# Turning the pairwise sums with Vector-engine transposes that read PSUM directly, without the SBUF staging copies and their semaphores

A Trainium2 kernel in raw Bass, reviewed for correctness before it was run.

## The reference

~~~python
import numpy as np
import jax
import jax.numpy as jnp
def _softmax(x, axis=-1):
    return jax.nn.softmax(x, axis=axis)
def _gelu(x):
    return jax.nn.gelu(x, approximate=True)
def _silu(x):
    return jax.nn.silu(x)
def _sigmoid(x):
    return jax.nn.sigmoid(x)
def _layernorm(x, axis=-1, eps=1e-05):
    m = jnp.mean(x, axis=axis, keepdims=True)
    v = jnp.var(x, axis=axis, keepdims=True)
    return (x - m) / jnp.sqrt(v + eps)
def _scatter_add(tgt, idx, src, axis=0):
    return tgt.at[idx].add(src)
def _segment_sum(src, seg, n):
    return jax.ops.segment_sum(src, seg, n)
kernel_name = 'mk_rec_standalone_d1_rec_r8_6c65bb'
def setup_inputs(seed: int=0):
    np.random.seed(seed)
    _w = jnp.asarray
    def _rec_inputs():
        import jax
        import jax.numpy as jnp
        _rk = jax.random.key(seed)
        r_dense_x = -0.00338568 + 1.0005 * jax.random.normal(jax.random.fold_in(_rk, 1), (512, 13), jnp.float32)
        r_cat_idx = jnp.stack([jax.random.randint(jax.random.fold_in(jax.random.fold_in(_rk, 2), 0), (512,), 2, 12500, jnp.int32), jax.random.randint(jax.random.fold_in(jax.random.fold_in(_rk, 2), 1), (512,), 1, 99999, jnp.int32), jax.random.randint(jax.random.fold_in(jax.random.fold_in(_rk, 2), 2), (512,), 0, 12500, jnp.int32), jax.random.randint(jax.random.fold_in(jax.random.fold_in(_rk, 2), 3), (512,), 5, 12500, jnp.int32), jax.random.randint(jax.random.fold_in(jax.random.fold_in(_rk, 2), 4), (512,), 20, 99993, jnp.int32), jax.random.randint(jax.random.fold_in(jax.random.fold_in(_rk, 2), 5), (512,), 0, 99993, jnp.int32), jax.random.randint(jax.random.fold_in(jax.random.fold_in(_rk, 2), 6), (512,), 2, 99999, jnp.int32), jax.random.randint(jax.random.fold_in(jax.random.fold_in(_rk, 2), 7), (512,), 2, 99995, jnp.int32), jax.random.randint(jax.random.fold_in(jax.random.fold_in(_rk, 2), 8), (512,), 0, 99999, jnp.int32), jax.random.randint(jax.random.fold_in(jax.random.fold_in(_rk, 2), 9), (512,), 2, 99986, jnp.int32), jax.random.randint(jax.random.fold_in(jax.random.fold_in(_rk, 2), 10), (512,), 4, 99999, jnp.int32), jax.random.randint(jax.random.fold_in(jax.random.fold_in(_rk, 2), 11), (512,), 15, 99999, jnp.int32), jax.random.randint(jax.random.fold_in(jax.random.fold_in(_rk, 2), 12), (512,), 0, 99989, jnp.int32), jax.random.randint(jax.random.fold_in(jax.random.fold_in(_rk, 2), 13), (512,), 5, 99990, jnp.int32), jax.random.randint(jax.random.fold_in(jax.random.fold_in(_rk, 2), 14), (512,), 2, 99996, jnp.int32), jax.random.randint(jax.random.fold_in(jax.random.fold_in(_rk, 2), 15), (512,), 3, 99994, jnp.int32), jax.random.randint(jax.random.fold_in(jax.random.fold_in(_rk, 2), 16), (512,), 0, 99998, jnp.int32), jax.random.randint(jax.random.fold_in(jax.random.fold_in(_rk, 2), 17), (512,), 13, 99998, jnp.int32), jax.random.randint(jax.random.fold_in(jax.random.fold_in(_rk, 2), 18), (512,), 10, 12498, jnp.int32), jax.random.randint(jax.random.fold_in(jax.random.fold_in(_rk, 2), 19), (512,), 0, 99999, jnp.int32), jax.random.randint(jax.random.fold_in(jax.random.fold_in(_rk, 2), 20), (512,), 0, 99995, jnp.int32), jax.random.randint(jax.random.fold_in(jax.random.fold_in(_rk, 2), 21), (512,), 1, 99998, jnp.int32), jax.random.randint(jax.random.fold_in(jax.random.fold_in(_rk, 2), 22), (512,), 1, 99997, jnp.int32), jax.random.randint(jax.random.fold_in(jax.random.fold_in(_rk, 2), 23), (512,), 2, 99989, jnp.int32), jax.random.randint(jax.random.fold_in(jax.random.fold_in(_rk, 2), 24), (512,), 6, 12500, jnp.int32), jax.random.randint(jax.random.fold_in(jax.random.fold_in(_rk, 2), 25), (512,), 2, 99995, jnp.int32)], axis=1)
        return (r_dense_x, r_cat_idx)
    r_dense_x, r_cat_idx = _rec_inputs()
    def _L0_rec_setup():
        import jax, jax.numpy as jnp
        import numpy as np
        N_CAT, N_CONT, E, VOCAB = (26, 13, 128, 12500)
        B = 2048
        DENSE_DIMS = [512, 256]
        TOP_DIMS = [1024, 1024, 512, 256]
        N_PAIRS = (N_CAT + 1) * N_CAT // 2
        TOP_IN = N_PAIRS + E
        def _dense_params(key, dims):
            Ws, bs, ks = ([], [], jax.random.split(key, len(dims) - 1))
            for i, k in enumerate(ks):
                fan_in, fan_out = (dims[i], dims[i + 1])
                Ws.append(jax.random.normal(k, (fan_in, fan_out), jnp.float32) / np.sqrt(fan_in).astype(np.float32))
                bs.append(jnp.zeros((fan_out,), jnp.float32))
            return (Ws, bs)
        key = jax.random.key(seed)
        k_x, k_i, k_e, k_b, k_t = jax.random.split(key, 5)
        dense_x = jax.random.normal(k_x, (B, N_CONT), jnp.float32)
        cat_idx = jax.random.randint(k_i, (B, N_CAT), 0, VOCAB, jnp.int64)
        emb_table = jax.random.normal(k_e, (N_CAT, VOCAB, E), jnp.float32) * 0.01
        (Wd1, Wd2, Wdf), (bd1, bd2, bdf) = _dense_params(k_b, [N_CONT] + DENSE_DIMS + [E])
        (Wt1, Wt2, Wt3, Wt4, Wo), (bt1, bt2, bt3, bt4, bo) = _dense_params(k_t, [TOP_IN] + TOP_DIMS + [1])
        return dict(dense_x=dense_x, cat_idx=cat_idx, emb_table=emb_table, Wd1=Wd1, bd1=bd1, Wd2=Wd2, bd2=bd2, Wdf=Wdf, bdf=bdf, Wt1=Wt1, bt1=bt1, Wt2=Wt2, bt2=bt2, Wt3=Wt3, bt3=bt3, Wt4=Wt4, bt4=bt4, Wo=Wo, bo=bo)
    _L0_rec_all = _L0_rec_setup()
    _L0_rec_in = {k: v for k, v in _L0_rec_all.items() if k in ('emb_table', 'Wd1', 'bd1', 'Wd2', 'bd2', 'Wdf', 'bdf', 'Wt1', 'bt1', 'Wt2', 'bt2', 'Wt3', 'bt3', 'Wt4', 'bt4', 'Wo', 'bo')}
    del _L0_rec_all
    return {'r_dense_x': r_dense_x, 'r_cat_idx': r_cat_idx, 'L0_rec_emb_table': _L0_rec_in['emb_table'], 'L0_rec_Wd1': _L0_rec_in['Wd1'], 'L0_rec_bd1': _L0_rec_in['bd1'], 'L0_rec_Wd2': _L0_rec_in['Wd2'], 'L0_rec_bd2': _L0_rec_in['bd2'], 'L0_rec_Wdf': _L0_rec_in['Wdf'], 'L0_rec_bdf': _L0_rec_in['bdf'], 'L0_rec_Wt1': _L0_rec_in['Wt1'], 'L0_rec_bt1': _L0_rec_in['bt1'], 'L0_rec_Wt2': _L0_rec_in['Wt2'], 'L0_rec_bt2': _L0_rec_in['bt2'], 'L0_rec_Wt3': _L0_rec_in['Wt3'], 'L0_rec_bt3': _L0_rec_in['bt3'], 'L0_rec_Wt4': _L0_rec_in['Wt4'], 'L0_rec_bt4': _L0_rec_in['bt4'], 'L0_rec_Wo': _L0_rec_in['Wo'], 'L0_rec_bo': _L0_rec_in['bo']}
def reference(r_dense_x, r_cat_idx, L0_rec_emb_table, L0_rec_Wd1, L0_rec_bd1, L0_rec_Wd2, L0_rec_bd2, L0_rec_Wdf, L0_rec_bdf, L0_rec_Wt1, L0_rec_bt1, L0_rec_Wt2, L0_rec_bt2, L0_rec_Wt3, L0_rec_bt3, L0_rec_Wt4, L0_rec_bt4, L0_rec_Wo, L0_rec_bo):
    import jax
    import jax.numpy as jnp
    def _L0_rec_ref(dense_x, cat_idx, emb_table, Wd1, bd1, Wd2, bd2, Wdf, bdf, Wt1, bt1, Wt2, bt2, Wt3, bt3, Wt4, bt4, Wo, bo):
        import jax, jax.numpy as jnp
        import numpy as np
        N_CAT, N_CONT, E, VOCAB = (26, 13, 128, 12500)
        B = 2048
        DENSE_DIMS = [512, 256]
        TOP_DIMS = [1024, 1024, 512, 256]
        N_PAIRS = (N_CAT + 1) * N_CAT // 2
        TOP_IN = N_PAIRS + E
        def _dense_params(key, dims):
            Ws, bs, ks = ([], [], jax.random.split(key, len(dims) - 1))
            for i, k in enumerate(ks):
                fan_in, fan_out = (dims[i], dims[i + 1])
                Ws.append(jax.random.normal(k, (fan_in, fan_out), jnp.float32) / np.sqrt(fan_in).astype(np.float32))
                bs.append(jnp.zeros((fan_out,), jnp.float32))
            return (Ws, bs)
        fm = emb_table[jnp.arange(N_CAT)[None, :], cat_idx]
        h = jax.nn.relu(dense_x @ Wd1 + bd1)
        h = jax.nn.relu(h @ Wd2 + bd2)
        dense = jax.nn.relu(h @ Wdf + bdf)
        Z = jnp.concatenate([fm, dense[:, None, :]], axis=1)
        S = jnp.einsum('bie,bje->bij', Z, Z)
        iu, ju = np.triu_indices(N_CAT + 1, k=1)
        interactions = S[:, iu, ju]
        x = jnp.concatenate([interactions, dense], axis=-1)
        x = jax.nn.relu(x @ Wt1 + bt1)
        x = jax.nn.relu(x @ Wt2 + bt2)
        x = jax.nn.relu(x @ Wt3 + bt3)
        x = jax.nn.relu(x @ Wt4 + bt4)
        return jax.nn.sigmoid(x @ Wo + bo)
    y = _L0_rec_ref(r_dense_x, r_cat_idx, L0_rec_emb_table, L0_rec_Wd1, L0_rec_bd1, L0_rec_Wd2, L0_rec_bd2, L0_rec_Wdf, L0_rec_bdf, L0_rec_Wt1, L0_rec_bt1, L0_rec_Wt2, L0_rec_bt2, L0_rec_Wt3, L0_rec_bt3, L0_rec_Wt4, L0_rec_bt4, L0_rec_Wo, L0_rec_bo)
    return y
_drawn_inputs = setup_inputs
def setup_inputs(seed=0):
    import zlib
    import numpy as np
    out = dict(_drawn_inputs(seed))
    spreads = {'L0_rec_bd1': (0.0, 0.8),
     'L0_rec_bd2': (0.0, 0.8),
     'L0_rec_bdf': (0.0, 0.8),
     'L0_rec_bt1': (0.0, 0.731),
     'L0_rec_bt2': (0.0, 0.285),
     'L0_rec_bt3': (0.0, 0.524),
     'L0_rec_bt4': (0.0, 0.8)}
    factors = {'r_dense_x': 4.758,
     'L0_rec_emb_table': 8.0,
     'L0_rec_Wd1': 5.207,
     'L0_rec_Wd2': 5.439,
     'L0_rec_Wdf': 3.865,
     'L0_rec_Wt1': 4.142,
     'L0_rec_Wt2': 2.74,
     'L0_rec_Wt3': 4.233,
     'L0_rec_Wt4': 3.12,
     'L0_rec_Wo': 4.006}
    for name, (base, spread) in spreads.items():
        noise = np.random.default_rng([zlib.crc32(name.encode()), seed]).standard_normal(out[name].shape)
        drawn = base * np.exp(spread * noise) if base else spread * noise
        out[name] = jnp.asarray(drawn.astype(out[name].dtype))
    for name, factor in factors.items():
        out[name] = (out[name] * factor).astype(out[name].dtype)
    return out
~~~

## The kernel before

This version passed the check below.

~~~python
import concourse.bass as bass
from concourse import mybir
from contextlib import ExitStack
F32 = mybir.dt.float32
F32R = mybir.dt.float32r
I32 = mybir.dt.int32
U32 = mybir.dt.uint32
ALU = mybir.AluOpType
ACT = mybir.ActivationFunctionType
P = 128
N_CAT, N_CONT, E, VOCAB = 26, 13, 128, 12500
BATCH = 512
TILES = BATCH // P
BOT = [N_CONT, 512, 256, E]
NZ = N_CAT + 1
HALF = NZ // 2
PAIRS = NZ * HALF
PAIR_CHUNKS = 3
IC = NZ // PAIR_CHUNKS
PC = IC * HALF
TOP = [PAIRS + E, 1024, 1024, 512, 256]
M1, M2, M3 = (n // P for n in TOP[1:4])
HALF2 = TOP[2] // 2
Q = 4
GROUPS = P // Q
ROUNDS = 4
ROUND = GROUPS // ROUNDS
ZG = 4
Z_GROUPS = [(f, min(ZG, N_CAT - f)) for f in range(0, N_CAT, ZG)]
NG = len(Z_GROUPS)
ACT_ZT, DVE_ZT = 5, 3
RING = 38
PRODUCTS_2, PRODUCTS_3 = 6 * M1, 3 * M2
FEATURES_1 = [{1: [0], 3: [1], 6: [2]}, {0: [0], 1: [1], 4: [2]}, {0: [0], 1: [1], 3: [2], 7: [3]}, {}]
FEATURES_2 = [{10: [3], 32: [4]}, {4: [3], 26: [4], 46: [5]}, {18: [4], 42: [5]}, {}]
FEATURES_3 = [{4: [5], 16: [6]}, {10: [6]}, {2: [6]}, {}]
GRAM_FROM = [PRODUCTS_3] * TILES
TURN_AFTER = 6
SUMS_3 = [0, 0, 0, 0]
RELU_3 = [2, 2, 2, 0]
TURN_2 = PRODUCTS_2 // 2 + 6
SPLIT_LOADS = M1 + M2 // 2
COLS = {}
_at = 0
for _name, _n in (("bd1", 4), ("bd2", 2), ("bdf", 1), ("bt1", M1), ("bo", 1)):
    COLS[_name] = _at
    _at += _n
N_SMALL = _at
ROW2, ROW3, ROW4, ROWO = 0, TOP[2], TOP[2] + TOP[3], TOP[2] + TOP[3] + TOP[4]
N_ROWS = ROWO + TOP[4]
def at_least(engine, sem, n):
    if n > 0:
        engine.wait_ge(sem, n)
def build(nc, x_t, cat_idx, emb, small, rows_in, wd1, wd2, wdf, wt1, wt2, wt3, wt4, out):
    ctx = ExitStack()
    with ctx:
        def sb(name, shape, dt=F32, where=ctx):
            return where.enter_context(nc.sbuf_tensor(name, shape, dt))
        def pb(name, shape, dt=F32):
            return ctx.enter_context(nc.psum_tensor(name, shape, dt))
        def sem(name):
            return ctx.enter_context(nc.semaphore(name))
        w1 = sb("w1", [P, PAIR_CHUNKS, TOP[1]])
        w2h = sb("w2h", [P, M1, TOP[2]], F32R)
        w3h = sb("w3h", [P, M2, TOP[3]], F32R)
        with ExitStack() as whole:
            w2 = sb("w2", [P, M1, TOP[2]], where=whole)
            w3 = sb("w3", [P, M2, TOP[3]], where=whole)
        w2l = sb("w2l", [P, M1, TOP[2]], F32R)
        w3l = sb("w3l", [P, M2, TOP[3]], F32R)
        w4 = sb("w4", [P, M3, TOP[4]])
        sm = sb("sm", [P, N_SMALL])
        bc = sb("bc", [P, N_ROWS])
        rows = sb("rows", [P, RING, E])
        zt = sb("zt", [P, GROUPS, Q, 32])
        s_ij = sb("s_ij", [P, NZ, GROUPS])
        raw = sb("raw", [P, 2, HALF2])
        xt = sb("xt", [P, PAIR_CHUNKS, P])
        dense_t = sb("dense_t", [P, BATCH])
        pre = sb("pre", [P, TILES, M1, P])
        ident = sb("ident", [P, P])
        row_of = sb("row_of", [P, TILES, N_CAT], I32)
        act = sb("act", [P, 2, HALF2])
        a3 = sb("a3", [P, M3, P])
        z4 = sb("z4", [P, 2, TOP[4]])
        logits = sb("logits", [P, TILES])
        probs = sb("probs", [P, TILES])
        table_warm = sb("table_warm", [P, 1])
        with ExitStack() as start:
            xb = sb("xb", [P, NZ + HALF, 32], where=start)
            with ExitStack() as first:
                wdf_sb = sb("wdf_sb", [P, 2, BOT[3]], where=first)
                idx = sb("idx", [P, TILES, N_CAT], I32, where=first)
                idx_clip = sb("idx_clip", [P, TILES, N_CAT], I32, where=first)
                idx_neg = sb("idx_neg", [P, TILES, N_CAT], I32, where=first)
                base = sb("base", [P, TILES, N_CAT], I32, where=first)
            xp = sb("xp", [P, NZ, HALF], where=start)
            sb("gap", [P, 2 * M1 * P - 32 * (NZ + HALF) - PAIRS], where=start)
            w1d = sb("w1d", [P, TOP[1]], where=start)
            wd2_sb = sb("wd2_sb", [P, 4, BOT[2]], where=start)
        a1h = sb("a1h", [P, M1, P], F32R)
        a1l = sb("a1l", [P, M1, P], F32R)
        a2h = sb("a2h", [P, M2, P], F32R)
        a2l = sb("a2l", [P, M2, P], F32R)
        xc = act[:, 0, :][0:N_CONT, :]
        wd1_sb = a3[:].rearrange("p a b -> p (a b)")[0:N_CONT, :]
        flat_pre = pre[:].rearrange("p t m b -> p (t m b)")
        h1 = flat_pre[:, 0:4 * BATCH].rearrange("p (m b) -> p m b", m=4)
        h2 = flat_pre[:, 4 * BATCH:6 * BATCH].rearrange("p (m b) -> p m b", m=2)
        tp = pb("tp", [P, 2, 512])
        gp = pb("gp", [P, 4, 512])
        mp = pb("mp", [P, 2, 512])
        idx_in = sem("idx_in")
        bottom_in = sem("bottom_in")
        small_in = sem("small_in")
        wd2_in = sem("wd2_in")
        w1d_in = sem("w1d_in")
        w1_in = [sem(f"w1_in{c}") for c in range(PAIR_CHUNKS)]
        w4_in = sem("w4_in")
        rows_sem = sem("rows_sem")
        w_in = [sem(f"w_in{n}") for n in range(SPLIT_LOADS)]
        base_made = sem("base_made")
        ident_made = sem("ident_made")
        zeroed = sem("zeroed")
        idx_step = sem("idx_step")
        gathered = [[sem(f"gathered{p}_{g}") for g in range(NG)] for p in range(2)]
        bot_ready = sem("bot_ready")
        bot_out = sem("bot_out")
        pre_ready = sem("pre_ready")
        pre_out = sem("pre_out")
        w_hi = sem("w_hi")
        w_lo = sem("w_lo")
        ft_ready = sem("ft_ready")
        zt_act = sem("zt_act")
        zt_dve = sem("zt_dve")
        gram_ready = sem("gram_ready")
        ex_act = sem("ex_act")
        ex_dve = sem("ex_dve")
        xb_ready = sem("xb_ready")
        xp_act = sem("xp_act")
        xp_dve = sem("xp_dve")
        pairs_ready = sem("pairs_ready")
        xt_ready = sem("xt_ready")
        l1_ready = sem("l1_ready")
        l1_out = sem("l1_out")
        a1_hi = sem("a1_hi")
        a1_lo = sem("a1_lo")
        l2_ready = sem("l2_ready")
        a2_hi = sem("a2_hi")
        a2_lo = sem("a2_lo")
        l3_ready = sem("l3_ready")
        raw_ready = sem("raw_ready")
        turned = sem("turned")
        a3_ready = sem("a3_ready")
        l4_ready = sem("l4_ready")
        z4_ready = sem("z4_ready")
        logits_ready = sem("logits_ready")
        probs_ready = sem("probs_ready")
        out_done = sem("out_done")
        def bias(name, m):
            return sm[:, COLS[name] + m:COLS[name] + m + 1]
        def blocks(r):
            return gp[:, r, 0:ROUND * NZ].rearrange("p (g j) -> p g j", g=ROUND)
        def sums(r):
            return s_ij[:, :, ROUND * r:ROUND * (r + 1)].rearrange("p j g -> p g j")
        def pairs_of(i0, n):
            flat = xb[:].rearrange("p a b -> p (a b)")
            return bass.AP(tensor=flat.tensor, offset=flat.offset + 33 * i0 + 32, ap=[list(flat.ap[0]), [33, n], [32, HALF]])
        def zt_features(g):
            f0, nf = Z_GROUPS[g]
            order = "p g q f -> p q g f" if g % 2 == 0 else "p g q f -> p f q g"
            return zt[:, :, :, f0:f0 + nf].rearrange(order)
        def transposed(g):
            nf = Z_GROUPS[g][1]
            order = "p (f q g) -> p q g f" if g % 2 == 0 else "p (f q g) -> p f q g"
            return gp[:, g % 4, 0:nf * P].rearrange(order, f=nf, q=Q)
        def turned_bank(t, h):
            return gp[:, 0, :] if t == TILES - 1 and h == 3 else tp[:, h % 2, :]
        def split_weights(n):
            if n < M1:
                return [w[:, n, :] for w in (w2, w2h, w2l)]
            k = 2 * (n - M1)
            return [w[:, k:k + 2, :].rearrange("p k n -> p (k n)") for w in (w3, w3h, w3l)]
        block = ctx.enter_context(nc.Block())
        @block.sync
        def _(sp):
            sp.dma_start(idx[:], cat_idx.rearrange("(t p) c -> p t c", p=P)).then_inc(idx_in, 16)
            sp.dma_start(wd1_sb[:], wd1).then_inc(bottom_in, 16)
            sp.dma_start(xc[:], x_t).then_inc(bottom_in, 16)
            sp.dma_start(sm[:], small).then_inc(small_in, 16)
            sp.dma_start(wd2_sb[:], wd2.rearrange("(k p) n -> p k n", p=P)).then_inc(wd2_in, 16)
            sp.wait_ge(idx_step, 4)
            sp.dma_start(wdf_sb[:], wdf.rearrange("(k p) n -> p k n", p=P)).then_inc(wd2_in, 16)
            def load_to_split(n):
                dst = split_weights(n)[0]
                if n < M1:
                    src = wt2[n * P:(n + 1) * P, :]
                else:
                    k = 2 * (n - M1)
                    src = wt3[k * P:(k + 2) * P, :].rearrange("(k p) n -> p k n", p=P)
                    dst = dst.rearrange("p (k n) -> p k n", k=2)
                sp.dma_start(dst, src).then_inc(w_in[n], 16)
            load_to_split(0)
            sp.dma_start(w1d[:], wt1[PAIRS:PAIRS + E, :]).then_inc(w1d_in, 16)
            for n in range(1, M1):
                if n >= 3:
                    sp.wait_ge(w_in[n - 2], 16)
                load_to_split(n)
            for c in range(PAIR_CHUNKS):
                if c < 2:
                    sp.wait_ge(w_in[M1 - 2 + c], 16)
                else:
                    sp.wait_ge(w1_in[0], 16)
                sp.dma_start(w1[0:PC, c, :], wt1[c * PC:(c + 1) * PC, :]).then_inc(w1_in[c], 16)
            for n in range(M1, SPLIT_LOADS):
                sp.wait_ge(w1_in[2] if n < M1 + 2 else w_in[n - 2], 16)
                load_to_split(n)
            sp.dma_start(w4[:], wt4.rearrange("(k p) n -> p k n", p=P)).then_inc(w4_in, 16)
            sp.dma_start(bc[:], bass.AP(tensor=rows_in.tensor, offset=rows_in.offset, ap=[[0, P], [1, N_ROWS]])).then_inc(rows_sem, 16)
            for t in range(TILES):
                sp.wait_ge(probs_ready, t + 1)
                sp.dma_start(out[t * P:(t + 1) * P, :], probs[:, t:t + 1]).then_inc(out_done, 16)
            sp.wait_ge(out_done, 16 * TILES)
        @block.gpsimd
        def _(pool):
            pool.iota(base[:], pattern=[[0, TILES], [VOCAB, N_CAT]], base=0, channel_multiplier=0).then_inc(base_made, 1)
            pool.memset(ident[:], 0.0).then_inc(ident_made, 1)
            pool.wait_ge(ident_made, 1)
            pool.affine_select(out=ident[:], in_=ident[:], compare_op=ALU.not_equal, fill=1.0, base=0,
                               pattern=[[-1, P]], channel_multiplier=1).then_inc(ident_made, 1)
            pool.wait_ge(idx_step, 4)
            for t in range(TILES):
                for f in range(N_CAT):
                    n = N_CAT * t + f
                    if n >= RING:
                        before, was = divmod(n - RING, N_CAT)
                        pool.wait_ge(ft_ready, NG * before + was // ZG + 1)
                    pool.indirect_dma_start(
                        out=rows[:, n % RING, :], out_offset=None, in_=emb.rearrange("c v e -> (c v) e"),
                        in_offset=bass.IndirectOffsetOnAxis(ap=row_of[:, t, f:f + 1].bitcast(U32), axis=0),
                    ).then_inc(gathered[t % 2][f // ZG], 16)
        @block.tensor
        def _(pe):
            def bottom():
                pe.wait_ge(bottom_in, 32)
                n = 0
                for m in range(4):
                    at_least(pe, bot_out, n - 1)
                    pe.matmul(mp[:, n % 2, :], wd1_sb[:, m * P:(m + 1) * P], xc[:], start=True, stop=True).then_inc(bot_ready, 1)
                    n += 1
                pe.wait_ge(wd2_in, 32)
                for m in range(2):
                    at_least(pe, bot_out, n - 1)
                    for k in range(4):
                        if m == 0:
                            pe.wait_ge(bot_out, k + 1)
                        last = pe.matmul(mp[:, n % 2, :], wd2_sb[:, k, m * P:(m + 1) * P], h1[:, k, :], start=(k == 0), stop=(k == 3))
                    last.then_inc(bot_ready, 1)
                    n += 1
                for k in range(2):
                    pe.wait_ge(bot_out, 4 + k + 1)
                    last = pe.matmul(mp[:, n % 2, :], wdf_sb[:, k, :], h2[:, k, :], start=(k == 0), stop=(k == 1))
                last.then_inc(bot_ready, 1)
            def dense_products(m):
                if m == 0:
                    pe.wait_ge(bot_out, 7)
                elif m >= 2:
                    pe.wait_ge(pre_out, m - 1)
                pe.matmul(mp[:, (m + 1) % 2, :], w1d[:, m * P:(m + 1) * P], dense_t[:], start=True, stop=True).then_inc(pre_ready, 1)
            def transpose_features(t, g):
                f0, nf = Z_GROUPS[g]
                pe.wait_ge(gathered[t % 2][g], 16 * nf * (t // 2 + 1))
                if g == 0:
                    at_least(pe, ex_act, 2 * t)
                    at_least(pe, ex_dve, 2 * t)
                elif g == 4:
                    pe.wait_ge(zt_act, ACT_ZT * t + 1)
                elif g == 5:
                    pe.wait_ge(zt_dve, DVE_ZT * t + 1)
                elif g == 6:
                    pe.wait_ge(zt_act, ACT_ZT * t + 3)
                for n in range(nf):
                    last = pe.transpose(gp[:, g % 4, n * P:(n + 1) * P], rows[:, (N_CAT * t + f0 + n) % RING, :], ident[:])
                last.then_inc(ft_ready, 1)
            def gram(t, g):
                r, k = divmod(g, ROUND)
                if g == 0:
                    pe.wait_ge(zt_act, ACT_ZT * (t + 1))
                    pe.wait_ge(zt_dve, DVE_ZT * (t + 1))
                for q in range(Q):
                    last = pe.matmul(gp[32 * q:32 * (q + 1), r, NZ * k:NZ * (k + 1)], zt[:, g, q, :], zt[:, g, q, 0:NZ], start=True, stop=True)
                if k == ROUND - 1:
                    last.then_inc(gram_ready, 1)
            def transpose_pairs(t):
                for c in range(PAIR_CHUNKS):
                    if c == 0:
                        pe.wait_ge(xp_act, t + 1)
                    if c == 1:
                        pe.wait_ge(xp_dve, t + 1)
                    src = xp[:, IC * c:IC * (c + 1), :].rearrange("p i d -> p (i d)")
                    last = pe.transpose(tp[0:PC, 1, c * P:(c + 1) * P], src, ident[:])
                last.then_inc(pairs_ready, 1)
            def layer_1(t):
                for m in range(M1):
                    for g in FEATURES_1[t].get(m, ()):
                        transpose_features(t + 1, g)
                    if m == 0:
                        pe.wait_ge(xt_ready, t + 1)
                    for k in range(PAIR_CHUNKS):
                        last = pe.matmul(tp[:, m // 4, (m % 4) * P:(m % 4 + 1) * P], w1[0:PC, k, m * P:(m + 1) * P], xt[0:PC, k, :],
                                         start=(k == 0), stop=(k == PAIR_CHUNKS - 1))
                    if m % 4 == 3:
                        last.then_inc(l1_ready, 1)
            def turn(t, h):
                pe.wait_ge(raw_ready, 3 * t + h + 1)
                for c in range(4):
                    last = pe.transpose(tp[:, h % 2, c * P:(c + 1) * P], raw[:, h % 2, c * P:(c + 1) * P], ident[:])
                last.then_inc(turned, 1)
            def layer_2(t):
                if t == 0:
                    pe.wait_ge(w_lo, M1)
                at_least(pe, z4_ready, t)
                for n in range(PRODUCTS_2):
                    for g in FEATURES_2[t].get(n, ()):
                        transpose_features(t + 1, g)
                    if n == TURN_2:
                        turn(t, 0)
                    h, k, part = n // (3 * M1), n % (3 * M1) // 3, n % 3
                    cols = slice(h * HALF2, (h + 1) * HALF2)
                    if h == 0 and k % 4 == 0 and part == 0:
                        pe.wait_ge(a1_hi, 2 * t + k // 4 + 1)
                    if h == 0 and k % 4 == 0 and part == 2:
                        pe.wait_ge(a1_lo, 2 * t + k // 4 + 1)
                    a, w = ((a1h, w2h), (a1h, w2l), (a1l, w2h))[part]
                    last = pe.matmul(mp[:, h, :], a[:, k, :], w[:, k, cols], start=(k == 0 and part == 0), stop=(k == M1 - 1 and part == 2))
                    if k == M1 - 1 and part == 2:
                        last.then_inc(l2_ready, 1)
            def layer_3(t):
                if t == 0:
                    pe.wait_ge(w_lo, SPLIT_LOADS)
                done = 0
                for n in range(PRODUCTS_3):
                    for g in FEATURES_3[t].get(n, ()):
                        transpose_features(t + 1, g)
                    if n == PRODUCTS_3 // 2:
                        turn(t, 1)
                    k, part = n // 3, n % 3
                    if k % 4 == 0 and part == 0:
                        pe.wait_ge(a2_hi, 2 * t + k // 4 + 1)
                    if k % 4 == 0 and part == 2:
                        pe.wait_ge(a2_lo, 2 * t + k // 4 + 1)
                    a, w = ((a2h, w3h), (a2h, w3l), (a2l, w3h))[part]
                    last = pe.matmul(mp[:, 0, :], a[:, k, :], w[:, k, :], start=(n == 0), stop=(n == PRODUCTS_3 - 1))
                    if n >= GRAM_FROM[t]:
                        gram(t + 1, done)
                        done += 1
                last.then_inc(l3_ready, 1)
                return done
            def layer_4(t):
                if t == 0:
                    pe.wait_ge(w4_in, 16)
                for k in range(M3):
                    if t < TILES - 1 and k == 0:
                        pe.wait_ge(a3_ready, t + 1)
                    if t == TILES - 1 and k % 2 == 0:
                        pe.wait_ge(a3_ready, t + 1 + k // 2)
                    last = pe.matmul(mp[:, 1, 0:TOP[4]], a3[:, k, :], w4[:, k, :], start=(k == 0), stop=(k == M3 - 1))
                last.then_inc(l4_ready, 1)
            bottom()
            pe.wait_ge(ident_made, 2)
            for g in range(2):
                transpose_features(0, g)
            pe.wait_ge(w1d_in, 16)
            for m in range(4):
                dense_products(m)
            transpose_features(0, 2)
            for m in range(4, M1):
                dense_products(m)
            for g in range(3, NG):
                transpose_features(0, g)
            for g in range(GROUPS):
                gram(0, g)
            transpose_pairs(0)
            for c in range(PAIR_CHUNKS):
                pe.wait_ge(w1_in[c], 16)
            pe.wait_ge(pre_out, M1)
            for t in range(TILES - 1):
                layer_1(t)
                layer_2(t)
                done = layer_3(t)
                for g in range(done, done + TURN_AFTER):
                    gram(t + 1, g)
                turn(t, 2)
                for g in range(done + TURN_AFTER, GROUPS):
                    gram(t + 1, g)
                layer_4(t)
                transpose_pairs(t + 1)
            t = TILES - 1
            layer_1(t)
            layer_2(t)
            layer_3(t)
            for h in range(2):
                pe.wait_ge(raw_ready, 3 * t + 2 + h + 1)
                for c in range(2):
                    last = pe.transpose(turned_bank(t, 2 + h)[:, c * P:(c + 1) * P], raw[:, 0, (2 * h + c) * P:(2 * h + c + 1) * P], ident[:])
                last.then_inc(turned, 1)
            layer_4(t)
        @block.scalar
        def _(sc):
            def split_hi(n):
                weights, high, _ = split_weights(n)
                sc.wait_ge(w_in[n], 16)
                sc.copy(high, weights).then_inc(w_hi, 1)
            def bottom_out(n):
                name, m, dst = (("bd1", n, h1[:, n, :]) if n < 4 else ("bd2", n - 4, h2[:, n - 4, :]) if n < 6 else ("bdf", 0, dense_t[:]))
                sc.wait_ge(bot_ready, n + 1)
                sc.activation(dst, mp[:, n % 2, :], ACT.Relu, bias=bias(name, m)).then_inc(bot_out, 1)
            def dense_products_out(m):
                sc.wait_ge(pre_ready, m + 1)
                sc.activation(pre[:, :, m, :], mp[:, (m + 1) % 2, :].rearrange("p (t b) -> p t b", t=TILES), ACT.Identity,
                              bias=bias("bt1", m)).then_inc(pre_out, 1)
            def features(t, g):
                sc.wait_ge(ft_ready, NG * t + g + 1)
                sc.copy(zt_features(g), transposed(g)).then_inc(zt_act, 1)
                if g == 0:
                    if t == 0:
                        sc.wait_ge(bot_out, 7)
                    sc.copy(zt[:, :, :, N_CAT].rearrange("p g q -> p q g"),
                            dense_t[:, t * P:(t + 1) * P].rearrange("p (q g) -> p q g", q=Q)).then_inc(zt_act, 1)
            def extract(t, r):
                if r == 0:
                    at_least(sc, xb_ready, 2 * t)
                sc.wait_ge(gram_ready, ROUNDS * t + r + 1)
                sc.copy(sums(r), blocks(r)).then_inc(ex_act, 1)
            def pairs_out(t):
                sc.wait_ge(xb_ready, 2 * t + 1)
                sc.copy(xp[:, 0:NZ - HALF, :], pairs_of(0, NZ - HALF)).then_inc(xp_act, 1)
                sc.wait_ge(pairs_ready, t + 1)
                sc.copy(xt[0:PC, :, :].rearrange("p c b -> p (c b)"), tp[0:PC, 1, 0:PAIR_CHUNKS * P]).then_inc(xt_ready, 1)
            def layer_1_hi(t, h):
                sc.wait_ge(l1_out, 2 * t + h + 1)
                sc.activation(a1h[:, 4 * h:4 * h + 4, :].rearrange("p m b -> p (m b)"), act[:, h, :], ACT.Relu).then_inc(a1_hi, 1)
            def layer_2_hi(t, h):
                sc.wait_ge(turned, 3 * t + h + 1)
                sc.activation(a2h[:, 4 * h:4 * h + 4, :].rearrange("p m b -> p (m b)"), tp[:, h, :], ACT.Relu).then_inc(a2_hi, 1)
            def relu_3(t):
                sc.wait_ge(turned, 3 * t + 3)
                sc.activation(a3[:].rearrange("p m b -> p (m b)"), tp[:, 0, :], ACT.Relu).then_inc(a3_ready, 1)
            def sigmoid(t):
                sc.wait_ge(logits_ready, t + 1)
                sc.activation(probs[:, t:t + 1], logits[:, t:t + 1], ACT.Sigmoid, bias=bias("bo", 0)).then_inc(probs_ready, 1)
            sc.wait_ge(ident_made, 2)
            sc.activation(table_warm[:], ident[:, 0:1], ACT.Sigmoid)
            sc.wait_ge(small_in, 16)
            for n in range(4):
                bottom_out(n)
            split_hi(0)
            split_hi(1)
            bottom_out(4)
            split_hi(2)
            split_hi(3)
            bottom_out(5)
            split_hi(4)
            bottom_out(6)
            sc.wait_ge(zeroed, 2)
            features(0, 0)
            for m in range(4):
                dense_products_out(m)
            features(0, 2)
            for m in range(4, M1):
                dense_products_out(m)
                if m % 2:
                    split_hi(5 + m // 2 - 2)
            split_hi(7)
            features(0, 4)
            split_hi(M1)
            split_hi(M1 + 1)
            features(0, 6)
            extract(0, 0)
            extract(0, 2)
            pairs_out(0)
            split_hi(M1 + 2)
            split_hi(M1 + 3)
            for t in range(TILES - 1):
                for m in range(M1):
                    for g in FEATURES_1[t].get(m, ()):
                        if g % 2 == 0:
                            features(t + 1, g)
                    if m == M1 - 2:
                        layer_1_hi(t, 0)
                layer_1_hi(t, 1)
                for n in range(PRODUCTS_2):
                    for g in FEATURES_2[t].get(n, ()):
                        if g % 2 == 0:
                            features(t + 1, g)
                    if t >= 1 and n == 1:
                        sigmoid(t - 1)
                    if n == TURN_2:
                        layer_2_hi(t, 0)
                for n in range(PRODUCTS_3):
                    for g in FEATURES_3[t].get(n, ()):
                        if g % 2 == 0:
                            features(t + 1, g)
                    if n == PRODUCTS_3 // 2:
                        layer_2_hi(t, 1)
                for r in range(ROUNDS):
                    if r == RELU_3[t]:
                        relu_3(t)
                    if r % 2 == 0:
                        extract(t + 1, r)
                pairs_out(t + 1)
            t = TILES - 1
            layer_1_hi(t, 0)
            layer_1_hi(t, 1)
            sigmoid(t - 1)
            layer_2_hi(t, 0)
            layer_2_hi(t, 1)
            for h in range(2):
                sc.wait_ge(turned, 3 * t + 2 + h + 1)
                sc.activation(a3[:, 2 * h:2 * h + 2, :].rearrange("p m b -> p (m b)"), turned_bank(t, 2 + h)[:, 0:2 * P], ACT.Relu).then_inc(a3_ready, 1)
            sigmoid(t)
        @block.vector
        def _(ve):
            ve.wait_ge(idx_in, 16)
            ve.tensor_scalar(idx_clip[:], idx[:], float(-VOCAB), float(VOCAB - 1), ALU.max, ALU.min).then_inc(idx_step, 1)
            ve.wait_ge(idx_step, 1)
            ve.tensor_scalar(idx_neg[:], idx_clip[:], 0.0, float(VOCAB), ALU.is_lt, ALU.mult).then_inc(idx_step, 1)
            ve.wait_ge(idx_step, 2)
            ve.tensor_tensor(idx[:], idx_clip[:], idx_neg[:], ALU.add).then_inc(idx_step, 1)
            ve.wait_ge(idx_step, 3)
            ve.wait_ge(base_made, 1)
            ve.tensor_tensor(row_of[:], idx[:], base[:], ALU.add).then_inc(idx_step, 1)
            ve.memset(s_ij[:], 0.0).then_inc(zeroed, 1)
            ve.memset(zt[:, :, :, NZ:32], 0.0).then_inc(zeroed, 1)
            def split_lo(n):
                weights, high, low = split_weights(n)
                ve.wait_ge(w_hi, n + 1)
                ve.tensor_tensor(low, weights, high.bitcast(F32), ALU.subtract).then_inc(w_lo, 1)
            def features(t, g):
                ve.wait_ge(ft_ready, NG * t + g + 1)
                ve.tensor_copy(zt_features(g), transposed(g)).then_inc(zt_dve, 1)
            def extract(t, r):
                if r == 1:
                    at_least(ve, xb_ready, 2 * t)
                ve.wait_ge(gram_ready, ROUNDS * t + r + 1)
                ve.tensor_copy(sums(r), blocks(r)).then_inc(ex_dve, 1)
            def turn_sums(t):
                ve.wait_ge(ex_act, 2 * (t + 1))
                ve.wait_ge(ex_dve, 2 * (t + 1))
                for x, n in ((xb[:, 0:NZ, :], NZ), (xb[:, NZ:NZ + HALF, :], HALF)):
                    ve.transpose(x.rearrange("p j i -> p (j i)"), s_ij[:, 0:n, :].rearrange("p j g -> p (j g)")).then_inc(xb_ready, 1)
                ve.wait_ge(xb_ready, 2 * (t + 1))
                ve.tensor_copy(xp[:, NZ - HALF:NZ, :], pairs_of(NZ - HALF, HALF)).then_inc(xp_dve, 1)
            def layer_1_sum(t, h):
                ve.wait_ge(l1_ready, 2 * t + h + 1)
                ve.tensor_tensor(act[:, h, :], tp[:, h, :], pre[:, t, 4 * h:4 * h + 4, :].rearrange("p m b -> p (m b)"), ALU.add).then_inc(l1_out, 1)
            def layer_1_lo(t, h):
                ve.wait_ge(a1_hi, 2 * t + h + 1)
                ve.scalar_tensor_tensor(out=a1l[:, 4 * h:4 * h + 4, :].rearrange("p m b -> p (m b)"), in0=act[:, h, :], scalar=0.0,
                                        in1=a1h[:, 4 * h:4 * h + 4, :].rearrange("p m b -> p (m b)").bitcast(F32),
                                        op0=ALU.max, op1=ALU.subtract).then_inc(a1_lo, 1)
            def layer_2_sum(t, h):
                ve.wait_ge(l2_ready, 2 * t + h + 1)
                ve.tensor_tensor(raw[:, h, :], mp[:, h, :], bc[:, ROW2 + h * HALF2:ROW2 + (h + 1) * HALF2], ALU.add).then_inc(raw_ready, 1)
            def layer_2_lo(t, h):
                ve.wait_ge(a2_hi, 2 * t + h + 1)
                ve.scalar_tensor_tensor(out=a2l[:, 4 * h:4 * h + 4, :].rearrange("p m b -> p (m b)"), in0=tp[:, h, :], scalar=0.0,
                                        in1=a2h[:, 4 * h:4 * h + 4, :].rearrange("p m b -> p (m b)").bitcast(F32),
                                        op0=ALU.max, op1=ALU.subtract).then_inc(a2_lo, 1)
            def layer_3_sum(t):
                ve.wait_ge(l3_ready, t + 1)
                ve.tensor_tensor(raw[:, 0, :], mp[:, 0, :], bc[:, ROW3:ROW3 + TOP[3]], ALU.add).then_inc(raw_ready, 1)
            def last_layers(t):
                ve.wait_ge(l4_ready, t + 1)
                ve.tensor_tensor(z4[:, 0, :], mp[:, 1, 0:TOP[4]], bc[:, ROW4:ROW4 + TOP[4]], ALU.add).then_inc(z4_ready, 1)
                ve.wait_ge(z4_ready, t + 1)
                ve.scalar_tensor_tensor(out=z4[:, 1, :], in0=z4[:, 0, :], scalar=0.0, in1=bc[:, ROWO:ROWO + TOP[4]], op0=ALU.max,
                                        op1=ALU.mult, accum_out=logits[:, t:t + 1]).then_inc(logits_ready, 1)
            for n in range(5):
                split_lo(n)
            features(0, 1)
            for n in range(5, 7):
                split_lo(n)
            features(0, 3)
            split_lo(7)
            split_lo(M1)
            split_lo(M1 + 1)
            features(0, 5)
            extract(0, 1)
            extract(0, 3)
            turn_sums(0)
            split_lo(M1 + 2)
            split_lo(M1 + 3)
            ve.wait_ge(rows_sem, 16)
            for t in range(TILES - 1):
                for m in range(M1):
                    for g in FEATURES_1[t].get(m, ()):
                        if g % 2:
                            features(t + 1, g)
                    if m == M1 // 2 - 1:
                        layer_1_sum(t, 0)
                    if m == M1 - 2:
                        layer_1_lo(t, 0)
                layer_1_sum(t, 1)
                layer_1_lo(t, 1)
                for n in range(PRODUCTS_2):
                    if n == PRODUCTS_2 // 2:
                        layer_2_sum(t, 0)
                    for g in FEATURES_2[t].get(n, ()):
                        if g % 2:
                            features(t + 1, g)
                    if n == TURN_2:
                        layer_2_lo(t, 0)
                layer_2_sum(t, 1)
                for n in range(PRODUCTS_3):
                    for g in FEATURES_3[t].get(n, ()):
                        if g % 2:
                            features(t + 1, g)
                    if n == PRODUCTS_3 // 2:
                        layer_2_lo(t, 1)
                for r in range(ROUNDS):
                    if r == SUMS_3[t]:
                        layer_3_sum(t)
                    if r % 2:
                        extract(t + 1, r)
                turn_sums(t + 1)
                last_layers(t)
            t = TILES - 1
            for h in range(2):
                layer_1_sum(t, h)
                layer_1_lo(t, h)
            for h in range(2):
                layer_2_sum(t, h)
                layer_2_lo(t, h)
            ve.wait_ge(l3_ready, t + 1)
            for h in range(2):
                ve.tensor_tensor(raw[:, 0, 2 * h * P:2 * (h + 1) * P], mp[:, 0, 2 * h * P:2 * (h + 1) * P],
                                 bc[:, ROW3 + 2 * h * P:ROW3 + 2 * (h + 1) * P], ALU.add).then_inc(raw_ready, 1)
            last_layers(t)
def pair_rows():
    rows = []
    for i in range(NZ):
        for d in range(1, HALF + 1):
            lo, hi = sorted((i, (i + d) % NZ))
            rows.append(lo * (2 * NZ - lo - 1) // 2 + hi - lo - 1)
    return rows
def kernel(**inputs):
    import numpy as np
    import concourse.bacc as bacc
    from concourse.bass_utils import run_bass_kernel_spmd as run
    a = {k.replace("L0_rec_", ""): np.asarray(v) for k, v in inputs.items()}
    small = np.concatenate([np.broadcast_to(a[n], (P, 1)) if n == "bo" else a[n].reshape(-1, P).T for n in COLS], axis=1)
    order = pair_rows() + list(range(PAIRS, PAIRS + E))
    laid_out = {
        "x_t": a["r_dense_x"].T, "cat_idx": a["r_cat_idx"], "emb": a["emb_table"], "small": small,
        "rows": np.concatenate([a[n].reshape(1, -1) for n in ("bt2", "bt3", "bt4", "Wo")], axis=1), "wd1": a["Wd1"], "wd2": a["Wd2"], "wdf": a["Wdf"],
        "wt1": a["Wt1"][order], "wt2": a["Wt2"], "wt3": a["Wt3"], "wt4": a["Wt4"],
    }
    nc = bacc.Bacc("TRN2", target_bir_lowering=False, num_devices=1)
    arrays, args = {}, []
    for name, x in laid_out.items():
        x = np.ascontiguousarray(x)
        arrays[f"in_{name}"] = x
        args.append(nc.dram_tensor(f"in_{name}", x.shape, mybir.dt.from_np(x.dtype), kind="ExternalInput").ap())
    args.append(nc.dram_tensor("out_0", (BATCH, 1), F32, kind="ExternalOutput").ap())
    build(nc, *args)
    r = run(nc, [arrays], core_ids=[0])
    return r.results[0]["out_0"]
~~~

## The change

The interaction sums of each batch tile were copied out of four PSUM banks into `s_ij` by the Scalar and Vector engines, and then transposed in 32x32 blocks into `xb`. This version drops `s_ij`, the `extract` copies and the semaphores `ex_act` and `ex_dve`. `turn_sums` now transposes straight from `gp` through a strided view, `sums(n)`. `gram_ready` is raised once per tile, and `xb_ready` tells TensorE when `gp` may be refilled.

~~~diff
--- before.py
+++ after.py
@@ -35,10 +35,8 @@
 FEATURES_2 = [{10: [3], 32: [4]}, {4: [3], 26: [4], 46: [5]}, {18: [4], 42: [5]}, {}]
 FEATURES_3 = [{4: [5], 16: [6]}, {10: [6]}, {2: [6]}, {}]
 GRAM_FROM = [PRODUCTS_3] * TILES
 TURN_AFTER = 6
-SUMS_3 = [0, 0, 0, 0]
-RELU_3 = [2, 2, 2, 0]
 TURN_2 = PRODUCTS_2 // 2 + 6
 SPLIT_LOADS = M1 + M2 // 2
 COLS = {}
 _at = 0
@@ -72,9 +70,8 @@
         sm = sb("sm", [P, N_SMALL])
         bc = sb("bc", [P, N_ROWS])
         rows = sb("rows", [P, RING, E])
         zt = sb("zt", [P, GROUPS, Q, 32])
-        s_ij = sb("s_ij", [P, NZ, GROUPS])
         raw = sb("raw", [P, 2, HALF2])
         xt = sb("xt", [P, PAIR_CHUNKS, P])
         dense_t = sb("dense_t", [P, BATCH])
         pre = sb("pre", [P, TILES, M1, P])
@@ -133,10 +130,8 @@
         ft_ready = sem("ft_ready")
         zt_act = sem("zt_act")
         zt_dve = sem("zt_dve")
         gram_ready = sem("gram_ready")
-        ex_act = sem("ex_act")
-        ex_dve = sem("ex_dve")
         xb_ready = sem("xb_ready")
         xp_act = sem("xp_act")
         xp_dve = sem("xp_dve")
         pairs_ready = sem("pairs_ready")
@@ -158,12 +153,10 @@
         probs_ready = sem("probs_ready")
         out_done = sem("out_done")
         def bias(name, m):
             return sm[:, COLS[name] + m:COLS[name] + m + 1]
-        def blocks(r):
-            return gp[:, r, 0:ROUND * NZ].rearrange("p (g j) -> p g j", g=ROUND)
-        def sums(r):
-            return s_ij[:, :, ROUND * r:ROUND * (r + 1)].rearrange("p j g -> p g j")
+        def sums(n):
+            return gp[:, :, 0:ROUND * NZ].rearrange("p r (k j) -> p j r k", k=ROUND)[:, 0:n, :, :]
         def pairs_of(i0, n):
             flat = xb[:].rearrange("p a b -> p (a b)")
             return bass.AP(tensor=flat.tensor, offset=flat.offset + 33 * i0 + 32, ap=[list(flat.ap[0]), [33, n], [32, HALF]])
         def zt_features(g):
@@ -270,10 +263,9 @@
             def transpose_features(t, g):
                 f0, nf = Z_GROUPS[g]
                 pe.wait_ge(gathered[t % 2][g], 16 * nf * (t // 2 + 1))
                 if g == 0:
-                    at_least(pe, ex_act, 2 * t)
-                    at_least(pe, ex_dve, 2 * t)
+                    at_least(pe, xb_ready, 2 * t)
                 elif g == 4:
                     pe.wait_ge(zt_act, ACT_ZT * t + 1)
                 elif g == 5:
                     pe.wait_ge(zt_dve, DVE_ZT * t + 1)
@@ -288,9 +280,9 @@
                     pe.wait_ge(zt_act, ACT_ZT * (t + 1))
                     pe.wait_ge(zt_dve, DVE_ZT * (t + 1))
                 for q in range(Q):
                     last = pe.matmul(gp[32 * q:32 * (q + 1), r, NZ * k:NZ * (k + 1)], zt[:, g, q, :], zt[:, g, q, 0:NZ], start=True, stop=True)
-                if k == ROUND - 1:
+                if g == GROUPS - 1:
                     last.then_inc(gram_ready, 1)
             def transpose_pairs(t):
                 for c in range(PAIR_CHUNKS):
                     if c == 0:
@@ -426,13 +418,8 @@
                     if t == 0:
                         sc.wait_ge(bot_out, 7)
                     sc.copy(zt[:, :, :, N_CAT].rearrange("p g q -> p q g"),
                             dense_t[:, t * P:(t + 1) * P].rearrange("p (q g) -> p q g", q=Q)).then_inc(zt_act, 1)
-            def extract(t, r):
-                if r == 0:
-                    at_least(sc, xb_ready, 2 * t)
-                sc.wait_ge(gram_ready, ROUNDS * t + r + 1)
-                sc.copy(sums(r), blocks(r)).then_inc(ex_act, 1)
             def pairs_out(t):
                 sc.wait_ge(xb_ready, 2 * t + 1)
                 sc.copy(xp[:, 0:NZ - HALF, :], pairs_of(0, NZ - HALF)).then_inc(xp_act, 1)
                 sc.wait_ge(pairs_ready, t + 1)
@@ -461,9 +448,9 @@
             split_hi(3)
             bottom_out(5)
             split_hi(4)
             bottom_out(6)
-            sc.wait_ge(zeroed, 2)
+            sc.wait_ge(zeroed, 1)
             features(0, 0)
             for m in range(4):
                 dense_products_out(m)
             features(0, 2)
@@ -475,10 +462,8 @@
             features(0, 4)
             split_hi(M1)
             split_hi(M1 + 1)
             features(0, 6)
-            extract(0, 0)
-            extract(0, 2)
             pairs_out(0)
             split_hi(M1 + 2)
             split_hi(M1 + 3)
             for t in range(TILES - 1):
@@ -502,13 +487,9 @@
                         if g % 2 == 0:
                             features(t + 1, g)
                     if n == PRODUCTS_3 // 2:
                         layer_2_hi(t, 1)
-                for r in range(ROUNDS):
-                    if r == RELU_3[t]:
-                        relu_3(t)
-                    if r % 2 == 0:
-                        extract(t + 1, r)
+                relu_3(t)
                 pairs_out(t + 1)
             t = TILES - 1
             layer_1_hi(t, 0)
             layer_1_hi(t, 1)
@@ -529,27 +510,20 @@
             ve.tensor_tensor(idx[:], idx_clip[:], idx_neg[:], ALU.add).then_inc(idx_step, 1)
             ve.wait_ge(idx_step, 3)
             ve.wait_ge(base_made, 1)
             ve.tensor_tensor(row_of[:], idx[:], base[:], ALU.add).then_inc(idx_step, 1)
-            ve.memset(s_ij[:], 0.0).then_inc(zeroed, 1)
             ve.memset(zt[:, :, :, NZ:32], 0.0).then_inc(zeroed, 1)
             def split_lo(n):
                 weights, high, low = split_weights(n)
                 ve.wait_ge(w_hi, n + 1)
                 ve.tensor_tensor(low, weights, high.bitcast(F32), ALU.subtract).then_inc(w_lo, 1)
             def features(t, g):
                 ve.wait_ge(ft_ready, NG * t + g + 1)
                 ve.tensor_copy(zt_features(g), transposed(g)).then_inc(zt_dve, 1)
-            def extract(t, r):
-                if r == 1:
-                    at_least(ve, xb_ready, 2 * t)
-                ve.wait_ge(gram_ready, ROUNDS * t + r + 1)
-                ve.tensor_copy(sums(r), blocks(r)).then_inc(ex_dve, 1)
             def turn_sums(t):
-                ve.wait_ge(ex_act, 2 * (t + 1))
-                ve.wait_ge(ex_dve, 2 * (t + 1))
+                ve.wait_ge(gram_ready, t + 1)
                 for x, n in ((xb[:, 0:NZ, :], NZ), (xb[:, NZ:NZ + HALF, :], HALF)):
-                    ve.transpose(x.rearrange("p j i -> p (j i)"), s_ij[:, 0:n, :].rearrange("p j g -> p (j g)")).then_inc(xb_ready, 1)
+                    ve.transpose(x, sums(n)).then_inc(xb_ready, 1)
                 ve.wait_ge(xb_ready, 2 * (t + 1))
                 ve.tensor_copy(xp[:, NZ - HALF:NZ, :], pairs_of(NZ - HALF, HALF)).then_inc(xp_dve, 1)
             def layer_1_sum(t, h):
                 ve.wait_ge(l1_ready, 2 * t + h + 1)
@@ -585,10 +559,8 @@
             split_lo(7)
             split_lo(M1)
             split_lo(M1 + 1)
             features(0, 5)
-            extract(0, 1)
-            extract(0, 3)
             turn_sums(0)
             split_lo(M1 + 2)
             split_lo(M1 + 3)
             ve.wait_ge(rows_sem, 16)
@@ -617,13 +589,9 @@
                         if g % 2:
                             features(t + 1, g)
                     if n == PRODUCTS_3 // 2:
                         layer_2_lo(t, 1)
-                for r in range(ROUNDS):
-                    if r == SUMS_3[t]:
-                        layer_3_sum(t)
-                    if r % 2:
-                        extract(t + 1, r)
+                layer_3_sum(t)
                 turn_sums(t + 1)
                 last_layers(t)
             t = TILES - 1
             for h in range(2):
~~~

## The check

The check is the build for the chip, then a run in the instruction-level simulator with its race detector on. The run must end, and the outputs must be finite and agree with the reference within bounds. The ways it can end:

A. it passes
B. a data race: two accesses to the same memory (SBUF, PSUM or DRAM) that nothing orders, a PSUM bank conflict among them
C. a semaphore race: a wait that different increments can meet, or an increment or clear that is not ordered with a wait and can change what the wait sees
D. deadlock or hang: instructions wait on each other for ever, whether the build finds the cycle, the simulator stops, or the run times out
E. NaN or inf turns up in an output or on the way
F. wrong values: finite, but they differ from the reference by more than the check allows
G. a read of memory that was never written or still holds another tile's data, or an access out of bounds
H. the build refuses the kernel: no space, an operand or instruction that the hardware rules do not allow, or a check of the builder such as low-precision accumulation
I. the chip stops the program with an error

## The review, before the run

**Layout.** The old path gave `s_ij[p, j, 8r+k] = gp[p, r, 27k+j]`. The new view `"p r (k j) -> p j r k"` with `k=8` has free steps 1 (j), 512 (r, four banks) and 27 (k). Walked in order it yields j, then 8r+k, which is the old stream. Each block of 32 elements is still one j with 32 groups. The second call takes j = 0..12 into `xb[:, 27:40]`, the wrap that `pairs_of` needs. Its largest index is (26+12+1)·32+26 = 1274, below 1280.

**Uninitialised reads.** Over g = 0..31 and q = 0..3 the gram matmuls write all 128 partitions and all 216 columns of each bank, which is exactly what `sums` reads. Stationary columns 27..31 come from the `zt` memset, so those rows are zero. The dropped memset of `s_ij` was redundant. `zeroed` now has one increment, and ScalarE waits for 1. TensorE inherits that order through `zt_act`.

**gram_ready.** It is raised at `g == GROUPS - 1`, once per tile, so it reaches 1..4. `turn_sums(t)` waits for `t + 1`. The one increment covers all 128 matmuls because matmuls complete in program order (Trainium skill, "TensorE: Matmul & The Clock Gate"). The old code already relied on this within a round.

**Reuse of gp.** Feature transposes of tile t start at g = 0 with `at_least(pe, xb_ready, 2 * t)`, so both reads of tile t-1 are finished. Groups 1 to 3 follow in program order. Gram overwrites the banks after `zt_act >= 5(t+1)` and `zt_dve >= 3(t+1)`, so the feature copies are done. During `turn_sums`, TensorE touches only `tp` and `mp`, and ScalarE reads `tp`, so no bank of `gp` is shared. The last tile's use of `gp[:, 0, :]` comes after `transpose_pairs(3)`, which waited for `xp_dve` and therefore for the transposes.

**xb and xp over a1h and a1l.** These share SBUF. Writing `xb` for tile t+1 follows `gram_ready`, hence layer 2 of tile t. ScalarE's write of `xp` follows `xb_ready >= 2t+1`. Its range ends at index 845, below 864, so the first transpose suffices. In the other direction, `layer_1_hi` waits for `l1_out`, which sits behind `xt_ready`, `xp_act` and `xp_dve`. Removing `s_ij` shifts later tensors by 3456 bytes, a multiple of 128, and leaves their overlaps unchanged.

**Deadlock.** TensorE runs six grams, then `turn(t, 2)`, which needs `layer_3_sum(t)`. VectorE issues that before `turn_sums(t + 1)`. ScalarE runs `relu_3(t)` before `pairs_out(t + 1)`, so `layer_4` gets `a3_ready`. VectorE reaches `last_layers` after the transposes, and these need only grams that precede `layer_4`. No cycle appears.

**Other PSUM uses.** `mp[:, 0, :]` is rewritten in layer 2 only after `z4_ready`. `tp[:, 0, :]` is rewritten only after `xt_ready`, which follows `relu_3`. No removed constant or helper is still referenced.

**Numerics.** The transpose moves fp32 values without arithmetic, so results should match the old path.

**Least trusted place.** This is `ve.transpose(x, sums(n))`. The output is `[128, n, 32]`, the input is `[128, n, 4, 8]`, and the old call flattened both to two dimensions. A builder that demands equal shapes or two dimensions would refuse it. Against that, the element counts agree (864 and 416), both are multiples of 32, and the input has three free dimensions. VectorE may read fp32 PSUM, and a later step of 2 KiB reaches the next bank of the same partition (Trainium skill, "PSUM — Partial Sum Buffer" and "SBUF — State Buffer"). No shown rule bars the operand, but no earlier line of the kernel proves it either.

Chances: A 0.65, B 0.03, C 0.01, D 0.02, E 0.01, F 0.05, G 0.02, H 0.20, I 0.01.

Forecast: A

## The result

The version passed the check. It also gave the right result on a Trainium2 chip.

## Why

**The view keeps the old order.** The removed path stored `s_ij[p, j, 8r+k]` and transposed each run of 32 groups for one j. The new line `rearrange("p r (k j) -> p j r k", k=ROUND)` walks the same values in the same order: j outermost, then four banks, then eight groups 27 columns apart. The output `x` has 32 elements per j, and the counts agree at 27·32 = 864 and 13·32 = 416. Had the view kept `p r k j`, with the cut to n moved to j, the counts would still agree, but each block of 32 would mix sums of different pairs, giving finite wrong values (not run).

**The builder took the shapes.** The old call flattened both operands to two dimensions. The new one gives `[128, n, 32]` and `[128, n, 4, 8]`. The code alone did not show that this would be accepted; the pass does, and the right result on the chip shows that the strided four-bank read gave the intended values there.

**gram_ready changed at both ends.** The increment moved to `if g == GROUPS - 1:` and the wait became `ve.wait_ge(gram_ready, t + 1)`. With the old `k == ROUND - 1` and the new wait, `turn_sums(0)` could read four banks after only the first round of products: a race (not run). With the old count of four per tile in the wait, VectorE would wait for ever (not run). The same pairing holds for `zeroed`: one memset remains, and ScalarE waits for 1. A wait left at 2 could never be met.

**Refill of gp.** The transposes now read `gp` themselves, so the banks are free only when both are done. `at_least(pe, xb_ready, 2 * t)` says so. A second chain says it too. TensorE's `transpose_pairs(t)` precedes `layer_1(t)`, where the next tile's group 0 is transposed. It waits for `xp_dve`, and VectorE raises that after `ve.wait_ge(xb_ready, 2 * (t + 1))`. A count too low in the first wait alone would therefore have been covered.

**Order inside VectorE and ScalarE.** In TensorE's code, `turn(t, 2)` stands after six grams and before the other 26. It waits for `raw_ready`, which VectorE raises in `layer_3_sum(t)`. VectorE runs that before `turn_sums(t + 1)`, which waits for the last gram. With those two calls swapped, VectorE would wait for grams that stand behind `turn(t, 2)`, while TensorE waited there for VectorE: a deadlock (not run). In ScalarE, `relu_3(t)` must precede `pairs_out(t + 1)`, because `layer_4(t)` needs `a3_ready` and stands before `transpose_pairs(t + 1)`.

**Written bytes.** The gram matmuls fill all 128 partitions and columns 0 to 215 of each bank, exactly what `sums` reads. The memset of `zt[:, :, :, NZ:32]` stays, so the padding rows are zero and not NaN.

**Not settled.** No run leaves out a single wait, so which of them are necessary rests on the trace above. No timing is shown, so whether the change made the kernel faster is open.

## On a chip

The version gave the right result on a chip, but that does not exclude every timing: two engines on one PSUM bank and quadrant at once raise an error or spoil reads on the chip, and near the edge of the overlap a read can be wrong without an error. This rests on the Trainium skill, "PSUM — Partial Sum Buffer"; that no such overlap on `gp` exists here rests on the waits in the code.

## The review in hindsight

The forecast was right. The deciding step was the layout: the view `p j r k` was walked with real strides and found to equal the old `s_ij` stream, and the reads were matched to the 216 columns that the gram matmuls write. The counts of `gram_ready`, `zeroed` and `xb_ready` and the order of `layer_3_sum` before `turn_sums` closed the rest.

The largest remaining doubt was the operand shape in `ve.transpose(x, sums(n))`, put at 0.20 for H. That was stated honestly as something no line of the kernel proved; only the run settled it.

One small gap: for the refill of `gp` by the next tile's feature transposes the review named only `at_least(pe, xb_ready, 2 * t)`. The wait for `xp_dve` in `transpose_pairs` already gives the same order, so that place was safer than the review made it look.

## What to carry to other kernels

When a staging copy is removed and the consumer reads PSUM directly, the release of the banks moves from the copy to the consumer: check that the producer's next write waits for the consumer's last read. When a semaphore changes from several increments per trip to one, check the increment and every wait together, with numbers for each trip. Write out the new view's strides in walking order and compare them with the old stream, and check that every element it names has been written.
